# A change to a kernel

A Trainium2 kernel in raw Bass for eight cores. Each change is traced through the code before it is run; then its result is given, and at the end why.

## The inputs

From the reference program:

~~~python
kernel_name = 'mk_seq_preln_d1_jaxref_4096_e9c594'
~~~

The reference program's inputs, by name, type and shape, before any split over the cores:

~~~text
L0_attn_hidden_states: float32 [1, 8192, 4096]
L0_attn_Wq: float32 [4096, 4096]
L0_attn_Wk: float32 [4096, 1024]
L0_attn_Wv: float32 [4096, 1024]
L0_attn_Wo: float32 [4096, 4096]
L0_ffn_qw_gate: int32 [11008, 4096]
L0_ffn_qw_up: int32 [11008, 4096]
L0_ffn_qw_down: int32 [4096, 11008]
L0_ffn_s_gate: float32 [11008, 32]
L0_ffn_z_gate: float32 [11008, 32]
L0_ffn_s_up: float32 [11008, 32]
L0_ffn_z_up: float32 [11008, 32]
L0_ffn_s_down: float32 [4096, 86]
L0_ffn_z_down: float32 [4096, 86]
~~~

## The kernel

This version passes the check below. Parts that the changes do not touch are left out, as marked.

~~~python
import math
import numpy as np
import ml_dtypes
import concourse.bass as bass
import concourse.mybir as mybir
from concourse.bass_utils import run_bass_kernel_spmd
F32 = mybir.dt.float32
BF16 = mybir.dt.bfloat16
I32 = mybir.dt.int32
AF = mybir.ActivationFunctionType
ALU = mybir.AluOpType
AX = mybir.AxisListType
NCORES = 8
S = 8192
H = 4096
TOK = 1024
HALO = 512
LTOK = TOK + HALO
NHT = H // 128
NH = 32
NKV = 8
HD = 128
GQ = NH // NKV
II = 11008
NIT = II // 128
SCALE = 1.0 / math.sqrt(HD)
EPS = 1e-5
THETA = 10000.0
KB = 1024
SBUF_BASE = 16512
NEG = -1e30
NKVS = 2 * NKV
NSL = NKVS + NH + 32
NRING = NSL - 4
STEPS = [(s, c) for c in range(3) for s in range(3)]
STEPS += [(s, c) for s in range(3, NKVS) for c in range(3)]
NST = len(STEPS)
EV = [("t", t) for t in range(4)]
EV += [("s", 0), ("t", 4), ("s", 1), ("t", 5), ("s", 2), ("t", 6), ("t", 7)]
EV += [("s", 3), ("t", 8), ("s", 4), ("t", 9), ("s", 5), ("t", 10), ("t", 11)]
EV += [("s", i) for i in range(6, NST)]
NAS = NKV * 8 * GQ
FILL = [(tt, dt) for lo, hi in ((0, 16), (16, 28)) for tt in range(2) for dt in range(lo, hi)]
FILL += [(tt, dt) for tt in range(2, 6) for dt in range(28)]
FILL += [(tt, dt) for lo, hi in ((0, 8), (8, 28)) for tt in (6, 7) for dt in range(lo, hi)]
NPRE = 32
PT = [32, 32, 22]
P0 = [0, 32, 64]
DCH = [[(0, 16), (16, 32)], [(0, 16), (16, 32)], [(0, 16), (16, 22)]]
DSUB = [[(0, 32)], [(0, 32)], [(0, 16), (16, 20), (20, 22)]]
CW = 16 * 128
NQ = 4
NB = 5
WHERE = []
# ... lines 55 to 57 left out
NCH = len(WHERE)
def gu_chunk(j, c):
    r = min(j // 32, 2)
    return r * NHT * 2 + j * 4 + c
def dn_chunk(m, c):
    return sum(PT[:m // NHT + 1]) * 4 + m * 2 + c
def cv(buf, a, b):
    return buf.ap().rearrange("p (k i) -> p k i", i=128)[:, a:b, :]
def pt_bank(n):
    return n % 5 % 2
ROW_BUF = [(0, 1), (1, 1), (4, 1), (5, 1), (2, 1), (3, 1), (0, 2), (1, 2), (2, 2), (3, 2), (0, 3), (1, 3)]
def row_of(t):
    return HALO + t * 128 if t < 8 else (t - 8) * 128
def first_token(c):
    return (c + 1) % 3 * 512
def fill_at(u):
    return 13 * u // 2
def k_steps(n):
    return len([1 for s, _ in STEPS[:n] if s % 2 == 0])
def v_steps(n):
    return len([1 for s, _ in STEPS[:n] if s % 2 == 1])
def build_program():
    nc = bass.Bass("TRN2", target_bir_lowering=False)
    def dram_in(name, shape, dt):
        return nc.dram_tensor(name, list(shape), dt, kind="ExternalInput").ap()
    def sb(name, shape, dtype, off):
        return nc.alloc_sbuf_tensor_at(name, shape, dtype, offset=SBUF_BASE + int(off))
    def sem(name):
        return nc.alloc_semaphore(name)
    x0s = dram_in("x0s", [LTOK, H], F32)
# ... lines 88 to 96 left out
    y_t = nc.dram_tensor("y_t", [H, TOK], F32, kind="ExternalOutput").ap()
    scr_x1 = nc.dram_tensor("scr_x1", [TOK, H], BF16, kind="Internal").ap()
    scr_xt = nc.dram_tensor("scr_xt", [NHT, 128, 4, 256], BF16, kind="Internal").ap()
    scr_y = [nc.dram_tensor(f"scr_y{r}", [H, TOK], F32, kind="Internal").ap() for r in range(2)]
    OFF_C = 0
    OFF_M = 12 * KB
    OFF_A = 13.5 * KB
    OFF_SL = 77.5 * KB
    OFF_R = 149.5 * KB
    OFF_W = 181.5 * KB
    tabk = sb("tabk", [128, 2 * LTOK], F32, OFF_C)
    tabq = sb("tabq", [128, 2 * TOK], F32, OFF_C)
    masks = sb("masks", [128, 768], BF16, OFF_C + 8 * KB)
    diag = [sb(f"diag{i}", [128, 128], BF16, OFF_C + 10 * KB + i * 256) for i in range(4)]
    bst2 = sb("bst2", [128, 8 * 48], F32, OFF_C + 10.5 * KB)
    ident = sb("ident", [128, 128], BF16, OFF_M)
    c_zero = sb("c_zero", [128, 1], F32, OFF_M + 256)
    root0 = sb("root0", [128, 1], F32, OFF_M + 1120)
    c_mh = sb("c_mh", [128, 1], F32, OFF_M + 1152)
    c_eps = sb("c_eps", [128, 1], F32, OFF_M + 1088)
# ... lines 117 to 119 left out
    nmx = sb("nmx", [128, 4], F32, OFF_M + 992)
    ssum = sb("ssum", [128, 4], F32, OFF_M + 1024)
    rsum = sb("rsum", [128, 4], F32, OFF_M + 1056)
    xo = sb("xo", [128, NHT * TOK], BF16, OFF_A)
    x1 = sb("x1", [128, 8 * H], BF16, OFF_A)
    x0e = [sb(f"x0e{i}", [128, 512], F32, OFF_A + i * 8 * KB + 6 * KB) for i in range(8)]
    hT = sb("hT", [128, 32 * TOK], BF16, OFF_A)
    kT = [sb(f"kT{g}", [128, LTOK], BF16, OFF_SL + (g + 1) * 8 * KB) for g in range(NKV)]
    vB = [sb(f"vB{g}", [128, 12 * 128], BF16, OFF_SL + (g + 1) * 8 * KB + 3 * KB) for g in range(NKV)]
# ... lines 129 to 135 left out
    x0st += [sb(f"x0st{i + 2}", [128, H], F32, OFF_R + i * 16 * KB) for i in range(2)]
    x0st += [sb(f"x0st{i + 4}", [128, H], F32, OFF_A + 32 * KB + i * 16 * KB) for i in range(2)]
    rt2q = sb("rt2q", [128, 512], F32, OFF_SL + 70 * KB)
    x0c = [sb(f"x0c{i}", [128, 512], F32, OFF_SL + 64 * KB + i * 2 * KB) for i in range(4)]
    xh = sb("xh", [128, NHT * HALO], BF16, OFF_R)
    qT = [sb(f"qT{i}", [128, GQ * TOK], BF16, OFF_R + i * 8 * KB) for i in range(2)]
    probs = [sb(f"probs{i}", [128, 640], BF16, OFF_R + 16 * KB + i * 1280) for i in range(3)]
    pT = [sb(f"pT{i}", [128, 2560], BF16, OFF_R + 16 * KB + 3840 + i * 5 * KB) for i in range(2)]
    rt1q = sb("rt1q", [128, 512], F32, OFF_R + 16 * KB + 3840 + 10 * KB)
    wl = [sb(f"wl{i}", [128, H], BF16, OFF_R + i * 8 * KB) for i in range(4)]
    w = [sb(f"w{i}", [128, H], BF16, OFF_W + i * 8 * KB) for i in range(3)]
    o_qw = [OFF_W, OFF_W + 8 * KB, OFF_R, OFF_R + 8 * KB]
    o_wb = [OFF_W + 16 * KB] + [OFF_R + 16 * KB + i * 4 * KB for i in range(4)]
    qw = [sb(f"qw{i}", [128, CW], I32, o_qw[i]) for i in range(NQ)]
    qf = [sb(f"qf{i}", [128, CW], F32, o_qw[i]) for i in range(NQ)]
# ... lines 151 to 159 left out
    def psum(name, shape, dtype):
        return nc.psum_tensor(name, shape, dtype)
# ... lines 162 to 171 left out
        ps = [s0, s1]
        pr = [b0, b1]
# ... lines 174 to 202 left out
    v_k = sem("v_k")
    a_vt = sem("a_vt")
    t_vt = sem("t_vt")
    v_v = sem("v_v")
    t_q = sem("t_q")
    v_rq = sem("v_rq")
    v_q = sem("v_q")
    t_s = sem("t_s")
    v_mx = sem("v_mx")
    a_ex = sem("a_ex")
    v_rc = sem("v_rc")
    v_dg = sem("v_dg")
    t_tb = sem("t_tb")
    a_pe = sem("a_pe")
    t_pv = sem("t_pv")
    v_at = sem("v_at")
    x0_ld = [sem(f"x0_ld{i}") for i in range(4)]
    xe_ld = sem("xe_ld")
    t_po = sem("t_po")
    v_po = sem("v_po")
    t_wf = sem("t_wf")
    t_wo = sem("t_wo")
# ... lines 225 to 252 left out
    attnT3 = attnT.ap().rearrange("p (h t) -> p h t", t=TOK)
    def xn_dst(t, q):
        if t >= 8:
            return xh3[:, 8 * q:8 * q + 8, (t - 8) * 128:(t - 7) * 128]
        return xo4[:, t // 4, 8 * q:8 * q + 8, t % 4 * 128:(t % 4 + 1) * 128]
    def eight(buf):
        return buf.ap().rearrange("p (k t) -> p k t", t=128)
    def xn_chunk(ht, c):
        if c == 2:
            return xh[:, ht * HALO:(ht + 1) * HALO]
        return xo[:, (c * NHT + ht) * 512:(c * NHT + ht + 1) * 512]
    def load_gu_chunk(sync, n):
        r, _, tile, c = WHERE[n]
        j = P0[r] + tile
        if c == 0:
            sync.dma_start(szg[j % 2][:], szgu_in[j]).then_inc(sg_ld[j % 2], 16)
        sync.dma_start(qw[n % NQ][:], qgu_in[j, c // 2, :, (c % 2) * CW:(c % 2 + 1) * CW]
                       ).then_inc(qw_ld[n % NQ], 16)
    def sp_prog(sync):
        sync.dma_start(ident[:], id_in[:]).then_inc(i_ld, 16)
        for t in range(12):
            b = ROW_BUF[t][0]
            if t >= 6:
                sync.wait_ge(a_n, t - 5 if t < 8 else t - 3)
            if t == 0:
                sync.dma_start(x0st[b][:, 0:2048], x0s[row_of(t):row_of(t) + 128, 0:2048]
# ... lines 279 to 281 left out
                continue
            sync.dma_start(x0st[b][:], x0s[row_of(t):row_of(t) + 128, :]).then_inc(x_ld[b], 16)
            if t == 4:
                sync.dma_start(tabk[:], csk_in[:]).then_inc(k_ld, 16)
        sync.wait_ge(v_k, 3 * NKV)
        sync.dma_start(tabq[:], csq_in[:]).then_inc(q_ld, 16)
        sync.dma_start(masks[:], mk_in[:]).then_inc(q_ld, 16)
        sync.wait_ge(t_q, 2 * NH)
        for tt in range(8):
            sync.dma_start(x0e[tt][:], x0s[HALO + tt * 128:HALO + (tt + 1) * 128, 0:512]
                           ).then_inc(xe_ld, 16)
        sync.wait_ge(v_at, 64)
        for i in range(4):
            sync.dma_start(x0c[i][:], x0s[HALO + i * 128:HALO + (i + 1) * 128, 512:1024]
                           ).then_inc(x0_ld[i], 16)
        for i in range(64):
            oc, tt = i // 8, i % 8
            sync.wait_ge(v_o, i + 1)
            sync.dma_start(scr_x1[tt * 128:(tt + 1) * 128, oc * 512:(oc + 1) * 512],
                           x1[:, tt * H + oc * 512:tt * H + (oc + 1) * 512]
# ... lines 302 to 307 left out
            if i == 55:
                load_gu_chunk(sync, 0)
                load_gu_chunk(sync, 1)
        sync.wait_ge(t_o, 64)
        for n in range(2, NCH):
            r, down, tile, c = WHERE[n]
            if n >= NQ:
                sync.wait_ge(v_w, n - NQ + 1)
            if not down:
                j = P0[r] + tile
                if c == 0 and j >= 2:
                    sync.wait_ge(v_w, gu_chunk(j - 2, 3) + 1)
                load_gu_chunk(sync, n)
            else:
# ... lines 322 to 330 left out
    def row_transposes(tensor, t):
        tensor.wait_ge(a_n, t + 1)
        for q in range(4):
            if t >= 1 and q == 0:
                tensor.wait_ge(v_t, t)
            elif t >= 1:
                tensor.wait_ge(a_t, 3 * (t - 1) + q)
            for i in range(8):
                ht = 8 * q + i
                mm = tensor.transpose(ptr[q][:, i * 128:(i + 1) * 128],
                                      xnst[t % 2][:, ht * 128:(ht + 1) * 128], ident[:])
            mm.then_inc(t_t, 1)
    def kv_step(tensor, i):
# ... lines 344 to 352 left out
        for ht in range(NHT):
            mm = tensor.matmul(pkv[i % 3][:], w[s % 3][:, ht * 128:(ht + 1) * 128], xn_chunk(ht, c),
                               start=(ht == 0), stop=(ht == NHT - 1))
        mm.then_inc(t_kv, 1)
    def v_transposes(tensor, i):
        iv = v_steps(i)
        tensor.wait_ge(a_vt, iv + 1)
        if iv >= 1:
            tensor.wait_ge(v_v, iv)
        for b in range(4):
            mm = tensor.transpose(pvt[:, b * 128:(b + 1) * 128],
                                  vt[iv % 2][:, b * 128:(b + 1) * 128], ident[:])
        mm.then_inc(t_vt, 1)
    def q_part(tensor, e, lo, hi):
        k, h = e // 4, e // 8
        n = NKVS + h
        if e % 4 == 0 and lo == 0:
            if e % 8 == 0:
                tensor.wait_ge(w_ld[n % 3], 16 * (n // 3 + 1))
            if k >= 2:
                tensor.wait_ge(v_rq, 3 * (k - 1))
        for i in range(lo, hi):
            ht = 8 * (e % 4) + i
            mm = tensor.matmul(pq[k % 2][:], w[n % 3][:, ht * 128:(ht + 1) * 128],
                               xn_chunk(ht, k % 2), start=(ht == 0), stop=(ht == NHT - 1))
        if e % 4 == 3 and hi == 8:
            mm.then_inc(t_q, 1)
    def scores(tensor, s):
        g, qt, hh = s // 32, s // 4 % 8, s % 4
        tensor.wait_ge(v_q, 2 * (4 * g + hh) + qt // 4 + 1)
        if s >= 2:
            tensor.wait_ge(a_ex, s - 1)
        p = ps[s % 2]
        qq = qT[g % 2][:, hh * TOK + qt * 128:hh * TOK + (qt + 1) * 128]
        k0 = qt * 128
        wd = 128 if qt >= 4 else 128 * (4 - qt)
        m0 = 128 if qt >= 4 else 256
        tensor.matmul(p[:, 0:512], qq, kT[g][:, k0:k0 + 512], start=True, stop=False)
        tensor.matmul(p[:, 0:wd], ident[:], masks[:, m0:m0 + wd], start=False, stop=True)
        tensor.matmul(p[:, 512:640], qq, kT[g][:, k0 + 512:k0 + 640], start=True, stop=False)
        tensor.matmul(p[:, 512:640], ident[:], masks[:, 0:128],
                      start=False, stop=True).then_inc(t_s, 1)
    def p_transposes(tensor, s):
        tensor.wait_ge(v_dg, s + 1)
        for j in range(5):
            b = 5 * s + j
            idx, i = b // 20, b // 4 % 5
            if b % 4 == 0:
                if i >= 2:
                    tensor.wait_ge(a_pe, 5 * idx + i - 1)
                elif idx >= 1 and i == 0:
                    tensor.wait_ge(a_pe, 5 * idx)
                elif idx >= 1:
                    tensor.wait_ge(v_at, idx)
            tensor.matmul(pr[pt_bank(b // 4)][:, b % 4 * 128:(b % 4 + 1) * 128],
                          probs[s % 3][:, j * 128:(j + 1) * 128], diag[s % 4][:],
                          start=True, stop=True).then_inc(t_tb, 1)
    def attend(tensor, idx):
        g, qt = idx // 8, idx % 8
        tensor.wait_ge(a_pe, 5 * idx + 5)
        p4 = pT[idx % 2].ap().rearrange("p (h j q) -> p h j q", h=GQ, j=5)
        for j in range(5):
            mm = tensor.matmul(pr[1][:], vB[g][:, (qt + j) * 128:(qt + j + 1) * 128], p4[:, :, j, :],
                               start=(j == 0), stop=(j == 4))
        mm.then_inc(t_pv, 1)
    def wo_part(tensor, lo, hi):
        for i in range(lo, hi):
            tt, dt = FILL[i]
            if dt == 0 and tt < 2:
                tensor.wait_ge(v_at, 48)
                tensor.wait_ge(v_rq, 3 * (2 * NH - 1 + tt))
            elif dt == 0:
                tensor.wait_ge(v_po, tt - 1)
            n = NKVS + NH + dt // 8
            if tt == 0 and dt == 24:
                tensor.wait_ge(v_at, 56)
                tensor.wait_ge(wl_ld[0], 16)
            elif tt == 0 and dt % 8 == 0:
                tensor.wait_ge(w_ld[n % 3], 16 * (n // 3 + 1))
            buf = w[n % 3] if dt < 24 else wl[0]
            mm = tensor.matmul(pq[tt % 2][:], attnT[:, dt * TOK + tt * 128:dt * TOK + (tt + 1) * 128],
                               buf[:, dt % 8 * 512:(dt % 8 + 1) * 512],
                               start=(dt == 0), stop=(dt == 27))
            if dt == 27:
                mm.then_inc(t_po, 1)
            elif tt == 7 and dt == 7:
                mm.then_inc(t_wf, 1)
    def x1_transposes(tensor, tt):
        for q in range(4):
            tensor.wait_ge(a_n2 if q < 2 else v_n2, tt + 1)
            if tt == 7 and q >= 2:
                tensor.wait_ge(v_o, 64)
            elif tt >= 1:
                tensor.wait_ge(v_t2 if q % 2 == 0 else a_t2, 2 * (tt - 1) + q // 2 + 1)
            for i in range(8):
                ht = 8 * q + i
                mm = tensor.transpose(ptn[tt][q][:, i * 128:(i + 1) * 128],
                                      x1[:, tt * H + ht * 128:tt * H + (ht + 1) * 128], ident[:])
            mm.then_inc(t_t2, 1)
    def last_tile(tensor, pst):
        for hf in range(2):
            for k in range(PT[2]):
                n = NCH - 2 + k // 16
                mm = tensor.matmul(pst[:, hf * 512:(hf + 1) * 512],
                                   wb[n % NB][:, k % 16 * 128:(k % 16 + 1) * 128],
                                   hT[:, k * TOK + hf * 512:k * TOK + (hf + 1) * 512],
                                   start=(k == 0), stop=(k == PT[2] - 1))
            mm.then_inc(t_w, 1)
    def pe_prog(tensor):
        tensor.wait_ge(i_ld, 16)
# ... lines 463 to 478 left out
        for s in range(NAS):
            e = NPRE + s
            u = e - 8 * NH
            scores(tensor, s)
            if e < 8 * NH:
                q_part(tensor, e, 0, 4)
            else:
                wo_part(tensor, fill_at(u), fill_at(u) + 3)
            if s >= 5 and s % 4 == 1:
                attend(tensor, s // 4 - 1)
            elif s >= 1:
                p_transposes(tensor, s - 1)
            if e < 8 * NH:
                q_part(tensor, e, 4, 8)
            else:
                wo_part(tensor, fill_at(u) + 3, fill_at(u + 1))
            if s >= 5 and s % 4 == 1:
                p_transposes(tensor, s - 1)
        wo_part(tensor, fill_at(32), fill_at(32) + 6)
        p_transposes(tensor, NAS - 1)
        wo_part(tensor, fill_at(32) + 6, len(FILL))
        attend(tensor, NAS // 4 - 1)
        tensor.wait_ge(v_at, 64)
        for tt in range(8):
            if tt < 2:
                tensor.wait_ge(v_po, 7 + tt)
            for dt in range(28, NHT):
                mm = tensor.matmul(po[tt][:], attnT[:, dt * TOK + tt * 128:dt * TOK + (tt + 1) * 128],
                                   wl[0][:, dt % 8 * 512:(dt % 8 + 1) * 512],
                                   start=(dt == 28), stop=(dt == NHT - 1))
            mm.then_inc(t_o, 1)
        for oc in range(1, 7):
            for kq in range(4):
                n = NKVS + NH + 4 * oc + kq
                tensor.wait_ge(w_ld[(n - 1) % 3], 16 * ((n - 1) // 3 + 1))
                for tt in range(8):
# ... lines 515 to 522 left out
                    if kq == 3:
                        mm.then_inc(t_o, 1)
                    elif tt == 7:
                        mm.then_inc(t_wo, 1)
        for i in range(4):
            tensor.wait_ge(wl_ld[i], 32 if i == 0 else 16)
        for tt in range(8):
# ... lines 530 to 610 left out
    def row_evict(vector, t):
        vector.wait_ge(t_t, 4 * t + 1)
        if t == 8:
            vector.wait_ge(a_n, 10)
        vector.tensor_copy(xn_dst(t, 0), eight(ptr[0])).then_inc(v_t, 1)
    def k_evict(vector, i):
# ... lines 617 to 621 left out
        c0 = first_token(c)
        vector.tensor_tensor(rt1k[0:64, :], p[64:128, :], tabk[0:64, LTOK + c0:LTOK + c0 + 512],
                             ALU.mult).then_inc(v_rk, 1)
        vector.tensor_tensor(rt1k[64:128, :], p[0:64, :], tabk[64:128, LTOK + c0:LTOK + c0 + 512],
                             ALU.mult).then_inc(v_rk, 1)
        vector.tensor_tensor(rt2k[:, :], p[:, :], tabk[:, c0:c0 + 512], ALU.mult).then_inc(v_rk, 1)
        vector.wait_ge(v_rk, 3 * (n + 1))
        vector.tensor_tensor(kT[s // 2][:, c0:c0 + 512], rt2k[:, :], rt1k[:, :],
                             ALU.add).then_inc(v_k, 1)
    def v_evict(vector, i):
        s, c = STEPS[i]
        iv = v_steps(i)
        vector.wait_ge(t_vt, iv + 1)
        c0 = first_token(c)
        vector.tensor_copy(vB[s // 2][:, c0:c0 + 512], pvt[:, 0:512]).then_inc(v_v, 1)
    def q_rope(vector, k, part):
        h, ch = k // 2, k % 2
        c0 = ch * 512
        p = pq[k % 2]
        if part == 0:
            vector.wait_ge(t_q, k + 1)
            vector.wait_ge(v_q, k)
            vector.tensor_tensor(rt1q[0:64, :], p[64:128, :], tabq[0:64, TOK + c0:TOK + c0 + 512],
                                 ALU.mult).then_inc(v_rq, 1)
        elif part == 1:
            vector.tensor_tensor(rt1q[64:128, :], p[0:64, :], tabq[64:128, TOK + c0:TOK + c0 + 512],
                                 ALU.mult).then_inc(v_rq, 1)
        elif part == 2:
            vector.tensor_tensor(rt2q[:, :], p[:, :], tabq[:, c0:c0 + 512], ALU.mult).then_inc(v_rq, 1)
        else:
            vector.wait_ge(v_rq, 3 * (k + 1))
            if h >= 8:
                vector.wait_ge(t_s, 32 * (h // 4 - 1))
            col = h % 4 * TOK + c0
            vector.tensor_tensor(qT[h // 4 % 2][:, col:col + 512], rt2q[:, :], rt1q[:, :],
                                 ALU.add).then_inc(v_q, 1)
    def diagonal(vector, s):
        vector.wait_ge(a_ex, s + 1)
        if s >= 4:
            vector.wait_ge(t_tb, 5 * (s - 3))
        vector.reciprocal(rsum[:, s % 4:s % 4 + 1], ssum[:, s % 4:s % 4 + 1]).then_inc(v_rc, 1)
        vector.wait_ge(v_rc, s + 1)
        vector.tensor_scalar(diag[s % 4][:], ident[:], rsum[:, s % 4:s % 4 + 1], None,
                             ALU.mult).then_inc(v_dg, 1)
    def attn_evict(vector, idx):
        g, qt = idx // 8, idx % 8
        vector.wait_ge(t_pv, idx + 1)
        vector.tensor_copy(attnT3[:, g * GQ:(g + 1) * GQ, qt * 128:(qt + 1) * 128],
                           pr[1].ap().rearrange("p (h q) -> p h q", h=GQ)).then_inc(v_at, 1)
    def wo_evict(vector, tt):
        vector.wait_ge(t_po, tt + 1)
        if tt == 0:
            vector.wait_ge(xe_ld, 128)
        vector.tensor_tensor(x0e[tt][:], pq[tt % 2][:], x0e[tt][:], ALU.add).then_inc(v_po, 1)
    def x1_evict(vector, i):
        oc, tt = i // 8, i % 8
        blk = x1[:, tt * H + oc * 512:tt * H + (oc + 1) * 512]
        vector.wait_ge(t_o, i + 1)
        if oc >= 1:
            vector.wait_ge(x0_ld[i % 4], 16 * (i // 4 - 1))
        else:
            vector.wait_ge(v_po, tt + 1)
        vector.tensor_tensor(blk, po[tt if oc < 7 else tt % 2][:],
                             x0c[i % 4][:] if oc >= 1 else x0e[tt][:], ALU.add).then_inc(v_o, 1)
        vector.wait_ge(v_o, i + 1)
        vector.bn_stats(bst2[:, tt * 48 + oc * 6:tt * 48 + oc * 6 + 6], blk).then_inc(v_os, 1)
    def x1_stats(vector, tt):
        st = mv2[tt]
        vector.wait_ge(v_os, 56 + tt + 1)
        vector.bn_aggr(st[:, 0:2], bst2[:, tt * 48:(tt + 1) * 48]).then_inc(v_s2, 1)
    def x1_norm(vector, tt):
        st = mv2[tt]
        vector.wait_ge(a_sq, 1 + tt + 1)
        vector.reciprocal(st[:, 2:3], st[:, 2:3]).then_inc(v_s2, 1)
        vector.wait_ge(v_s2, 3 * tt + 2)
        vector.tensor_scalar(st[:, 3:4], st[:, 0:1], st[:, 2:3], -1.0,
                             ALU.mult, ALU.mult).then_inc(v_s2, 1)
        vector.wait_ge(v_s2, 3 * tt + 3)
        vector.wait_ge(x_st, 56 * 16)
        vector.wait_ge(xl_st[tt], 16)
        half = x1[:, tt * H + 2048:(tt + 1) * H]
        vector.tensor_scalar(half, half, st[:, 2:3], st[:, 3:4], ALU.mult, ALU.add).then_inc(v_n2, 1)
    def x2_evict(vector, tt):
        for q in (0, 2):
            vector.wait_ge(t_t2, 4 * tt + q + 1)
            vector.tensor_copy(x2nT3[:, 8 * q:8 * q + 8, tt * 128:(tt + 1) * 128],
                               eight(ptn[tt][q])).then_inc(v_t2, 1)
# ... lines 709 to 738 left out
    def dve_prog(vector):
# ... lines 740 to 756 left out
            if kind == "s" and i >= 2 and STEPS[i - 2][0] % 2 == 1:
                v_evict(vector, i - 2)
            late = [i] if kind == "s" else []
        v_evict(vector, NST - 2)
        vector.wait_ge(q_ld, 32)
        for k in range(NPRE // 4 - 1):
            for part in range(4):
                q_rope(vector, k, part)
            if k == 0:
                v_evict(vector, NST - 1)
        vector.wait_ge(i_ld, 16)
        for s in range(NAS):
            if s >= 1:
                diagonal(vector, s - 1)
            vector.wait_ge(t_s, s + 1)
            vector.tensor_reduce(nmx[:, s % 4:s % 4 + 1], ps[s % 2][:, 0:640],
                                 axis=AX.X, op=ALU.max, negate=True).then_inc(v_mx, 1)
            k = NPRE // 4 - 1 + s // 4
            if k < 2 * NH:
                q_rope(vector, k, s % 4)
            if s >= 5 and s % 4 == 1:
                attn_evict(vector, s // 4 - 1)
            u = NPRE + s - 8 * NH
            if u >= 1:
                for i in range(fill_at(u - 1), fill_at(u)):
                    if FILL[i][1] == 27:
                        wo_evict(vector, FILL[i][0])
        diagonal(vector, NAS - 1)
        wo_evict(vector, 6)
        wo_evict(vector, 7)
        attn_evict(vector, NAS // 4 - 1)
        for i in range(56):
            x1_evict(vector, i)
        for tt in range(8):
            if tt == 4:
                dequantize(vector, 0)
            x1_evict(vector, 56 + tt)
# ... lines 794 to 799 left out
        for n in range(1, NCH + NB):
            if n >= NCH + NB - 2:
# ... lines 802 to 808 left out
                vector.tensor_tensor(yo[m % 2][:, cols], pp[(NHT - 1) % 4][:, cols],
                                     yi[m % 2][:, cols], ALU.add).then_inc(v_y, 1)
            elif n >= NB:
                r, down, tile, c = WHERE[n - NB]
                if not down and c == 3:
# ... lines 814 to 816 left out
                    vector.tensor_tensor(hT[:, tile * TOK:(tile + 1) * TOK], sil[j % 2][:],
                                         pp[2 * (tile % 2) + 1][:], ALU.mult).then_inc(v_h, 1)
                    if r == 0:
                        vector.wait_ge(xr_ld[j % 2], (j // 2 + 1) * 16)
# ... lines 821 to 825 left out
                if down and c == 1:
# ... lines 827 to 833 left out
                    if r == 0:
                        vector.tensor_tensor(
                            yo[m % 2].ap().rearrange("p (t a i) -> p t a i", a=4, i=32),
                            pp[tile % 4].ap().rearrange("p (t a i) -> p t a i", a=4, i=32),
                            yib[m % 2].ap().rearrange("p (a t i) -> p t a i", a=4, i=32),
                            ALU.add).then_inc(v_y, 1)
                    else:
                        vector.tensor_tensor(yo[m % 2][:], pp[tile % 4][:], yi[m % 2][:],
                                             ALU.add).then_inc(v_y, 1)
            if n < NCH:
                dequantize(vector, n)
    def row_normalize(scalar, t):
        st = mv[t % 2]
        scalar.wait_ge(g_b, 3 * t + 3)
        if t >= 2:
            scalar.wait_ge(t_t, 4 * (t - 1))
        scalar.activation(xnst[t % 2][:], x0st[ROW_BUF[t][0]][:], AF.Identity, bias=st[:, 3:4],
                          scale=st[:, 2:3]).then_inc(a_n, 1)
    def xt_load(scalar, m):
        scalar.dma_start(xr[m % 2].ap().rearrange("p (t h) -> p t h", h=128),
                         scr_x1.rearrange("(t p) h -> p t h", p=128)[:, :, m * 128:(m + 1) * 128]
                         ).then_inc(xr_ld[m % 2], 16)
    def xt_store(scalar, m):
        scalar.wait_ge(v_xt, m + 1)
        for a in range(4):
            scalar.dma_start(scr_xt[m, :, a, :].rearrange("(b h) x -> h b x", b=4),
                             xq[m % 2][a * 32:(a + 1) * 32, :].rearrange("h (b x) -> h b x", b=4)
                             ).then_inc(xt_st[m % 2], 16)
    def act_prog(scalar):
        scalar.wait_ge(v_pre, 1)
        row_normalize(scalar, 0)
        late = None
        for kind, i in EV:
            if kind == "t":
                if i + 1 < 12 and i % 4 != 3:
# ... lines 869 to 871 left out
                for q in (1, 2, 3):
                    scalar.wait_ge(t_t, 4 * i + q + 1)
                    scalar.activation(xn_dst(i, q), eight(ptr[q]), AF.Copy).then_inc(a_t, 1)
                if i + 1 < 12 and i % 4 == 3:
                    row_normalize(scalar, i + 1)
            if late is not None:
                iv = v_steps(late)
                scalar.wait_ge(t_kv, late + 1)
                if iv >= 2:
                    scalar.wait_ge(t_vt, iv - 1)
                scalar.activation(vt[iv % 2][:], pkv[late % 3][:], AF.Copy).then_inc(a_vt, 1)
            late = i if kind == "s" and STEPS[i][0] % 2 == 1 else None
        iv = v_steps(late)
        scalar.wait_ge(t_kv, late + 1)
        scalar.wait_ge(t_vt, iv - 1)
        scalar.activation(vt[iv % 2][:], pkv[late % 3][:], AF.Copy).then_inc(a_vt, 1)
        nb = 0
        for s in range(NAS + 1):
            if s < NAS:
                scalar.wait_ge(v_mx, s + 1)
                if s >= 3:
                    scalar.wait_ge(t_tb, 5 * (s - 2))
                if s >= 4:
                    scalar.wait_ge(v_dg, s - 3)
                scalar.activation(probs[s % 3][:], ps[s % 2][:, 0:640], AF.Exp,
                                  bias=nmx[:, s % 4:s % 4 + 1],
                                  accum_out=ssum[:, s % 4:s % 4 + 1]).then_inc(a_ex, 1)
            while 4 * nb + 4 <= 5 * s:
                idx = nb // 5
                scalar.wait_ge(t_tb, 4 * nb + 4)
                if idx >= 2:
                    scalar.wait_ge(t_pv, idx - 1)
                scalar.activation(pT[idx % 2][:, nb % 5 * 512:(nb % 5 + 1) * 512], pr[pt_bank(nb)][:],
                                  AF.Copy).then_inc(a_pe, 1)
                nb += 1
        scalar.wait_ge(v_at, 64)
        scalar.activation(root0[:], c_zero[:], AF.Sqrt, bias=c_eps[:]).then_inc(a_sq, 1)
        scalar.wait_ge(x_st, 56 * 16)
        for tt in range(9):
            if tt < 8:
                scalar.wait_ge(v_s2, 3 * tt + 1)
                scalar.activation(mv2[tt][:, 2:3], mv2[tt][:, 1:2], AF.Sqrt,
                                  bias=c_eps[:]).then_inc(a_sq, 1)
            if tt >= 1:
                for q in (1, 3):
                    scalar.wait_ge(t_t2, 4 * (tt - 1) + q + 1)
                    scalar.activation(x2nT3[:, 8 * q:8 * q + 8, (tt - 1) * 128:tt * 128],
                                      eight(ptn[tt - 1][q]), AF.Copy).then_inc(a_t2, 1)
            if tt < 8:
                half = x1[:, tt * H:tt * H + 2048]
                scalar.wait_ge(v_s2, 3 * tt + 3)
                scalar.wait_ge(xl_st[tt], 16)
                scalar.activation(half, half, AF.Identity, bias=mv2[tt][:, 3:4],
                                  scale=mv2[tt][:, 2:3]).then_inc(a_n2, 1)
        xt_load(scalar, 0)
        xt_load(scalar, 1)
        for r in range(3):
            for tile in range(PT[r]):
# ... lines 930 to 935 left out
                scalar.activation(sil[j % 2][:], pp[2 * (tile % 2)][:], AF.Silu,
                                  bias=c_zero[:]).then_inc(a_si, 1)
                if r == 0 and tile >= 1:
                    xt_store(scalar, tile - 1)
# ... lines 940 to 968 left out
        for i in range(2):
            scalar.wait_ge(y_st[i], (3 * NHT // 2 + i) * 16)
    def row_scale(gpsimd, t):
        st = mv[t % 2]
        gpsimd.wait_ge(v_b, 2 * t + 2)
        gpsimd.tensor_tensor(st[:, 1:2], st[:, 1:2], c_eps[:], ALU.add).then_inc(g_b, 1)
        gpsimd.wait_ge(g_b, 3 * t + 1)
        gpsimd.tensor_tensor(st[:, 2:3], st[:, 1:2], c_mh[:], ALU.pow).then_inc(g_b, 1)
        gpsimd.wait_ge(g_b, 3 * t + 2)
        gpsimd.tensor_scalar(st[:, 3:4], st[:, 0:1], st[:, 2:3], -1.0,
                             ALU.mult, ALU.mult).then_inc(g_b, 1)
    def pool_prog(gpsimd):
        gpsimd.wait_ge(v_pre, 1)
        for t in range(12):
            row_scale(gpsimd, t)
            if t in (1, 2, 4):
                n = t // 2 if t > 1 else 0
                gpsimd.wait_ge(a_n, t)
                gpsimd.dma_start(w[n][:], w_in[n]).then_inc(w_ld[n], 16)
        for n in range(3, NSL):
            m = n - 3
            if n >= NRING:
                if n == NRING:
                    gpsimd.wait_ge(v_at, 64)
                    gpsimd.wait_ge(t_o, 8)
                gpsimd.dma_start(wl[n - NRING][:], w_in[n]).then_inc(wl_ld[n - NRING], 16)
                continue
            if n == NKVS + NH + 3:
                gpsimd.wait_ge(t_s, 32 * (NKV - 1))
                gpsimd.dma_start(wl[0][:], w_in[n]).then_inc(wl_ld[0], 16)
                continue
            slot = n if n < NKVS + NH + 3 else n - 1
            if m >= NKVS + NH + 4:
                oc, kq = (m - NKVS - NH) // 4, (m - NKVS - NH) % 4
                if kq < 3:
                    gpsimd.wait_ge(t_wo, 3 * oc + kq - 2)
                else:
                    gpsimd.wait_ge(t_o, 8 * oc + 8)
            elif n == NKVS + NH + 4:
                gpsimd.wait_ge(t_wf, 1)
            elif m >= NKVS + NH:
                gpsimd.wait_ge(t_po, 8)
            elif m >= NKVS:
                gpsimd.wait_ge(t_q, 2 * (m - NKVS) + 2)
            else:
                gpsimd.wait_ge(t_kv, STEPS.index((m, 2)) + 1)
            gpsimd.dma_start(w[slot % 3][:], w_in[n]).then_inc(w_ld[slot % 3], 16)
    with nc.Block() as block:
        block.sync(sp_prog)
        block.tensor(pe_prog)
        block.vector(dve_prog)
        block.scalar(act_prog)
        block.gpsimd(pool_prog)
    nc.finalize()
    return nc
_CACHE = {}
# ... lines 1025 to 1032 left out
    def cols(w):
        return w.reshape(NHT, 128, -1, 128).transpose(2, 1, 0, 3).reshape(-1, 128, H)
# ... lines 1035 to 1041 left out
    idx = np.concatenate([
        p[None, :] * 64 + np.arange(64)[:, None],
        8192 + p[None, :] * 16 + np.arange(16)[:, None],
        10240 + p[None, :] * 4 + np.arange(4)[:, None],
        10752 + p[None, :] * 2 + np.arange(2)[:, None]])
    runs = [p // 2, 64 + p // 8, 80 + p // 32, 84 + p // 64]
    def gu(q):
        q = np.asarray(q, dtype=np.int32)[idx.reshape(-1)].reshape(NIT, 128, 128, NHT)
        return q.transpose(0, 2, 3, 1).reshape(NIT, 128, NHT * 128)
    def gu_s(s):
        s = np.asarray(s, dtype=np.float32)[idx.reshape(-1)].reshape(NIT, 128, 32)
        return np.repeat(s.transpose(0, 2, 1), 4, axis=1)
# ... lines 1054 to 1067 left out
    ident = np.eye(128, dtype=np.float32).astype(ml_dtypes.bfloat16)
# ... lines 1069 to 1074 left out
        lo = c * TOK - HALO
# ... lines 1076 to 1098 left out
def kernel(**inputs):
    if "nc" not in _CACHE:
        _CACHE["nc"] = build_program()
    nc = _CACHE["nc"]
    in_maps = _host_inputs(inputs)
    res = run_bass_kernel_spmd(nc, in_maps, core_ids=list(range(NCORES)))
    parts = [np.asarray(res.results[c]["y_t"], dtype=np.float32).reshape(32, 128, TOK)
             .transpose(2, 1, 0).reshape(TOK, H) for c in range(NCORES)]
    return np.concatenate(parts, axis=0).reshape(1, S, H)
~~~

## The check

Each version is built for the chip and then run in the instruction-level simulator with its race detector on. The run must end, and the outputs must be finite and agree with the reference within bounds. A version can fail by a data race, a semaphore race, a deadlock, NaN or inf, wrong values, a read of memory that it has not written, or a refusal by the build. The simulator fills memory that was never written with NaN and refuses most reads of bytes that still belong to an earlier tile. The race detector takes semaphore waits and drains, with what follows from them, as order. Queue order serves between TensorE's matmuls and transposes, except in the row-tile case below; on another engine it does not order a compute instruction's write after an earlier compute instruction's read, whatever the distance. It also counts as data races, when nothing orders them, two engines on one PSUM bank and 32-partition quadrant, reads included; two matmuls from different row tiles of one tiling mode into one bank and quadrant; and two Pool instructions in which different Q7 cores both read or both write the same 16 partitions, the cores being counted from each operand's start partition. A wait on an engine's compute instruction covers its earlier compute instructions. Most reads of SBUF or PSUM bytes last written under another tensor's name are refused, padding included.

## Change 1, to the kernel above

~~~diff
--- before.py
+++ after.py
@@ -40,7 +40,7 @@
 EV += [("s", 3), ("t", 8), ("s", 4), ("t", 9), ("s", 5), ("t", 10), ("t", 11)]
 EV += [("s", i) for i in range(6, NST)]
 NAS = NKV * 8 * GQ
-FILL = [(tt, dt) for lo, hi in ((0, 16), (16, 28)) for tt in range(2) for dt in range(lo, hi)]
+FILL = [(tt, dt) for lo, hi in ((0, 16), (16, 24), (24, 28)) for tt in range(2) for dt in range(lo, hi)]
 FILL += [(tt, dt) for tt in range(2, 6) for dt in range(28)]
 FILL += [(tt, dt) for lo, hi in ((0, 8), (8, 28)) for tt in (6, 7) for dt in range(lo, hi)]
 NPRE = 32
@@ -63,8 +63,6 @@
     return sum(PT[:m // NHT + 1]) * 4 + m * 2 + c
 def cv(buf, a, b):
     return buf.ap().rearrange("p (k i) -> p k i", i=128)[:, a:b, :]
-def pt_bank(n):
-    return n % 5 % 2
 ROW_BUF = [(0, 1), (1, 1), (4, 1), (5, 1), (2, 1), (3, 1), (0, 2), (1, 2), (2, 2), (3, 2), (0, 3), (1, 3)]
 def row_of(t):
     return HALO + t * 128 if t < 8 else (t - 8) * 128
@@ -107,7 +105,6 @@
     tabk = sb("tabk", [128, 2 * LTOK], F32, OFF_C)
     tabq = sb("tabq", [128, 2 * TOK], F32, OFF_C)
     masks = sb("masks", [128, 768], BF16, OFF_C + 8 * KB)
-    diag = [sb(f"diag{i}", [128, 128], BF16, OFF_C + 10 * KB + i * 256) for i in range(4)]
     bst2 = sb("bst2", [128, 8 * 48], F32, OFF_C + 10.5 * KB)
     ident = sb("ident", [128, 128], BF16, OFF_M)
     c_zero = sb("c_zero", [128, 1], F32, OFF_M + 256)
@@ -139,9 +136,10 @@
     x0c = [sb(f"x0c{i}", [128, 512], F32, OFF_SL + 64 * KB + i * 2 * KB) for i in range(4)]
     xh = sb("xh", [128, NHT * HALO], BF16, OFF_R)
     qT = [sb(f"qT{i}", [128, GQ * TOK], BF16, OFF_R + i * 8 * KB) for i in range(2)]
-    probs = [sb(f"probs{i}", [128, 640], BF16, OFF_R + 16 * KB + i * 1280) for i in range(3)]
-    pT = [sb(f"pT{i}", [128, 2560], BF16, OFF_R + 16 * KB + 3840 + i * 5 * KB) for i in range(2)]
-    rt1q = sb("rt1q", [128, 512], F32, OFF_R + 16 * KB + 3840 + 10 * KB)
+    probs = [sb(f"probs{i}", [128, 640], BF16, OFF_C + 9.5 * KB + i * 1280) for i in range(2)]
+    tq = [sb(f"tq{i}", [128, 1280], BF16, OFF_R + 16 * KB + i * 2560) for i in range(2)]
+    pT = [sb(f"pT{i}", [128, 2560], BF16, OFF_R + 21 * KB + i * 5 * KB) for i in range(2)]
+    rt1q = sb("rt1q", [128, 512], F32, OFF_W + 24 * KB)
     wl = [sb(f"wl{i}", [128, H], BF16, OFF_R + i * 8 * KB) for i in range(4)]
     w = [sb(f"w{i}", [128, H], BF16, OFF_W + i * 8 * KB) for i in range(3)]
     o_qw = [OFF_W, OFF_W + 8 * KB, OFF_R, OFF_R + 8 * KB]
@@ -206,16 +204,16 @@
     v_v = sem("v_v")
     t_q = sem("t_q")
     v_rq = sem("v_rq")
-    v_q = sem("v_q")
+    g_q = sem("g_q")
     t_s = sem("t_s")
     v_mx = sem("v_mx")
     a_ex = sem("a_ex")
     v_rc = sem("v_rc")
-    v_dg = sem("v_dg")
-    t_tb = sem("t_tb")
-    a_pe = sem("a_pe")
+    a_nm = sem("a_nm")
+    v_tb = sem("v_tb")
+    p_ld = [sem(f"p_ld{i}") for i in range(4)]
     t_pv = sem("t_pv")
-    v_at = sem("v_at")
+    a_at = sem("a_at")
     x0_ld = [sem(f"x0_ld{i}") for i in range(4)]
     xe_ld = sem("xe_ld")
     t_po = sem("t_po")
@@ -286,11 +284,23 @@
         sync.wait_ge(v_k, 3 * NKV)
         sync.dma_start(tabq[:], csq_in[:]).then_inc(q_ld, 16)
         sync.dma_start(masks[:], mk_in[:]).then_inc(q_ld, 16)
-        sync.wait_ge(t_q, 2 * NH)
-        for tt in range(8):
-            sync.dma_start(x0e[tt][:], x0s[HALO + tt * 128:HALO + (tt + 1) * 128, 0:512]
-                           ).then_inc(xe_ld, 16)
-        sync.wait_ge(v_at, 64)
+        for p in range(NAS // 2):
+            if p == (8 * NH - NPRE) // 2:
+                sync.wait_ge(t_q, 2 * NH)
+                for tt in range(8):
+                    sync.dma_start(x0e[tt][:], x0s[HALO + tt * 128:HALO + (tt + 1) * 128, 0:512]
+                                   ).then_inc(xe_ld, 16)
+            sync.wait_ge(v_tb, 2 * p + 2)
+            if p >= 4:
+                sync.wait_ge(t_pv, p // 2 - 1)
+            src = tq[p % 2].ap().rearrange("p (h b x) -> p h b x", h=2, b=4)
+            dst = pT[p // 2 % 2].ap().rearrange("p (h a x) -> p h a x", h=GQ, a=4)
+            h0 = p % 2 * 2
+            for a in range(4):
+                for b in range(4):
+                    sync.dma_start(dst[b * 32:(b + 1) * 32, h0:h0 + 2, a, :],
+                                   src[a * 32:(a + 1) * 32, :, b, :]).then_inc(p_ld[p % 4], 16)
+        sync.wait_ge(a_at, 64)
         for i in range(4):
             sync.dma_start(x0c[i][:], x0s[HALO + i * 128:HALO + (i + 1) * 128, 512:1024]
                            ).then_inc(x0_ld[i], 16)
@@ -379,7 +389,7 @@
             mm.then_inc(t_q, 1)
     def scores(tensor, s):
         g, qt, hh = s // 32, s // 4 % 8, s % 4
-        tensor.wait_ge(v_q, 2 * (4 * g + hh) + qt // 4 + 1)
+        tensor.wait_ge(g_q, 2 * (4 * g + hh) + qt // 4 + 1)
         if s >= 2:
             tensor.wait_ge(a_ex, s - 1)
         p = ps[s % 2]
@@ -392,40 +402,28 @@
         tensor.matmul(p[:, 512:640], qq, kT[g][:, k0 + 512:k0 + 640], start=True, stop=False)
         tensor.matmul(p[:, 512:640], ident[:], masks[:, 0:128],
                       start=False, stop=True).then_inc(t_s, 1)
-    def p_transposes(tensor, s):
-        tensor.wait_ge(v_dg, s + 1)
-        for j in range(5):
-            b = 5 * s + j
-            idx, i = b // 20, b // 4 % 5
-            if b % 4 == 0:
-                if i >= 2:
-                    tensor.wait_ge(a_pe, 5 * idx + i - 1)
-                elif idx >= 1 and i == 0:
-                    tensor.wait_ge(a_pe, 5 * idx)
-                elif idx >= 1:
-                    tensor.wait_ge(v_at, idx)
-            tensor.matmul(pr[pt_bank(b // 4)][:, b % 4 * 128:(b % 4 + 1) * 128],
-                          probs[s % 3][:, j * 128:(j + 1) * 128], diag[s % 4][:],
-                          start=True, stop=True).then_inc(t_tb, 1)
     def attend(tensor, idx):
         g, qt = idx // 8, idx % 8
-        tensor.wait_ge(a_pe, 5 * idx + 5)
-        p4 = pT[idx % 2].ap().rearrange("p (h j q) -> p h j q", h=GQ, j=5)
+        for p in (2 * idx, 2 * idx + 1):
+            tensor.wait_ge(p_ld[p % 4], 256 * (p // 4 + 1))
+        if idx >= 2:
+            tensor.wait_ge(a_at, idx - 1)
+        p5 = pT[idx % 2].ap().rearrange("p (h a j i) -> p h a j i", h=GQ, a=4, j=5)
         for j in range(5):
-            mm = tensor.matmul(pr[1][:], vB[g][:, (qt + j) * 128:(qt + j + 1) * 128], p4[:, :, j, :],
-                               start=(j == 0), stop=(j == 4))
+            mm = tensor.matmul(pr[idx % 2][:], vB[g][:, (qt + j) * 128:(qt + j + 1) * 128],
+                               p5[:, :, :, j, :], start=(j == 0), stop=(j == 4))
         mm.then_inc(t_pv, 1)
     def wo_part(tensor, lo, hi):
         for i in range(lo, hi):
             tt, dt = FILL[i]
             if dt == 0 and tt < 2:
-                tensor.wait_ge(v_at, 48)
+                tensor.wait_ge(a_at, 48)
                 tensor.wait_ge(v_rq, 3 * (2 * NH - 1 + tt))
             elif dt == 0:
                 tensor.wait_ge(v_po, tt - 1)
             n = NKVS + NH + dt // 8
             if tt == 0 and dt == 24:
-                tensor.wait_ge(v_at, 56)
+                tensor.wait_ge(a_at, 56)
                 tensor.wait_ge(wl_ld[0], 16)
             elif tt == 0 and dt % 8 == 0:
                 tensor.wait_ge(w_ld[n % 3], 16 * (n // 3 + 1))
@@ -484,21 +482,16 @@
                 q_part(tensor, e, 0, 4)
             else:
                 wo_part(tensor, fill_at(u), fill_at(u) + 3)
-            if s >= 5 and s % 4 == 1:
-                attend(tensor, s // 4 - 1)
-            elif s >= 1:
-                p_transposes(tensor, s - 1)
+            if s >= 10 and s % 4 == 2:
+                attend(tensor, s // 4 - 2)
             if e < 8 * NH:
                 q_part(tensor, e, 4, 8)
             else:
                 wo_part(tensor, fill_at(u) + 3, fill_at(u + 1))
-            if s >= 5 and s % 4 == 1:
-                p_transposes(tensor, s - 1)
-        wo_part(tensor, fill_at(32), fill_at(32) + 6)
-        p_transposes(tensor, NAS - 1)
-        wo_part(tensor, fill_at(32) + 6, len(FILL))
+        wo_part(tensor, fill_at(32), len(FILL))
+        attend(tensor, NAS // 4 - 2)
         attend(tensor, NAS // 4 - 1)
-        tensor.wait_ge(v_at, 64)
+        tensor.wait_ge(a_at, 64)
         for tt in range(8):
             if tt < 2:
                 tensor.wait_ge(v_po, 7 + tt)
@@ -640,7 +633,7 @@
         p = pq[k % 2]
         if part == 0:
             vector.wait_ge(t_q, k + 1)
-            vector.wait_ge(v_q, k)
+            vector.wait_ge(g_q, k)
             vector.tensor_tensor(rt1q[0:64, :], p[64:128, :], tabq[0:64, TOK + c0:TOK + c0 + 512],
                                  ALU.mult).then_inc(v_rq, 1)
         elif part == 1:
@@ -648,26 +641,20 @@
                                  ALU.mult).then_inc(v_rq, 1)
         elif part == 2:
             vector.tensor_tensor(rt2q[:, :], p[:, :], tabq[:, c0:c0 + 512], ALU.mult).then_inc(v_rq, 1)
-        else:
-            vector.wait_ge(v_rq, 3 * (k + 1))
-            if h >= 8:
-                vector.wait_ge(t_s, 32 * (h // 4 - 1))
-            col = h % 4 * TOK + c0
-            vector.tensor_tensor(qT[h // 4 % 2][:, col:col + 512], rt2q[:, :], rt1q[:, :],
-                                 ALU.add).then_inc(v_q, 1)
-    def diagonal(vector, s):
+    def reciprocal(vector, s):
         vector.wait_ge(a_ex, s + 1)
         if s >= 4:
-            vector.wait_ge(t_tb, 5 * (s - 3))
+            vector.wait_ge(a_nm, s - 3)
         vector.reciprocal(rsum[:, s % 4:s % 4 + 1], ssum[:, s % 4:s % 4 + 1]).then_inc(v_rc, 1)
-        vector.wait_ge(v_rc, s + 1)
-        vector.tensor_scalar(diag[s % 4][:], ident[:], rsum[:, s % 4:s % 4 + 1], None,
-                             ALU.mult).then_inc(v_dg, 1)
-    def attn_evict(vector, idx):
-        g, qt = idx // 8, idx % 8
-        vector.wait_ge(t_pv, idx + 1)
-        vector.tensor_copy(attnT3[:, g * GQ:(g + 1) * GQ, qt * 128:(qt + 1) * 128],
-                           pr[1].ap().rearrange("p (h q) -> p h q", h=GQ)).then_inc(v_at, 1)
+    def block_transpose(vector, s):
+        p = s // 2
+        vector.wait_ge(a_nm, s + 1)
+        if p >= 2 and s % 2 == 0:
+            vector.wait_ge(p_ld[(p - 2) % 4], 256 * ((p - 2) // 4 + 1))
+        col = s % 2 * 640
+        vector.transpose(tq[p % 2][:, col:col + 640].rearrange("p (b j i) -> p b j i", b=4, i=32),
+                         probs[s % 2].ap().rearrange("p (j b k) -> p b j k", j=5, k=32)
+                         ).then_inc(v_tb, 1)
     def wo_evict(vector, tt):
         vector.wait_ge(t_po, tt + 1)
         if tt == 0:
@@ -760,31 +747,29 @@
         v_evict(vector, NST - 2)
         vector.wait_ge(q_ld, 32)
         for k in range(NPRE // 4 - 1):
-            for part in range(4):
+            for part in range(3):
                 q_rope(vector, k, part)
             if k == 0:
                 v_evict(vector, NST - 1)
         vector.wait_ge(i_ld, 16)
         for s in range(NAS):
-            if s >= 1:
-                diagonal(vector, s - 1)
             vector.wait_ge(t_s, s + 1)
             vector.tensor_reduce(nmx[:, s % 4:s % 4 + 1], ps[s % 2][:, 0:640],
                                  axis=AX.X, op=ALU.max, negate=True).then_inc(v_mx, 1)
             k = NPRE // 4 - 1 + s // 4
-            if k < 2 * NH:
+            if k < 2 * NH and s % 4 < 3:
                 q_rope(vector, k, s % 4)
-            if s >= 5 and s % 4 == 1:
-                attn_evict(vector, s // 4 - 1)
+            if s >= 1:
+                block_transpose(vector, s - 1)
+            reciprocal(vector, s)
             u = NPRE + s - 8 * NH
             if u >= 1:
                 for i in range(fill_at(u - 1), fill_at(u)):
                     if FILL[i][1] == 27:
                         wo_evict(vector, FILL[i][0])
-        diagonal(vector, NAS - 1)
+        block_transpose(vector, NAS - 1)
         wo_evict(vector, 6)
         wo_evict(vector, 7)
-        attn_evict(vector, NAS // 4 - 1)
         for i in range(56):
             x1_evict(vector, i)
         for tt in range(8):
@@ -859,6 +844,12 @@
             scalar.dma_start(scr_xt[m, :, a, :].rearrange("(b h) x -> h b x", b=4),
                              xq[m % 2][a * 32:(a + 1) * 32, :].rearrange("h (b x) -> h b x", b=4)
                              ).then_inc(xt_st[m % 2], 16)
+    def attn_evict(scalar, idx):
+        g, qt = idx // 8, idx % 8
+        scalar.wait_ge(t_pv, idx + 1)
+        scalar.activation(attnT3[:, g * GQ:(g + 1) * GQ, qt * 128:(qt + 1) * 128],
+                          pr[idx % 2].ap().rearrange("p (h q) -> p h q", h=GQ),
+                          AF.Copy).then_inc(a_at, 1)
     def act_prog(scalar):
         scalar.wait_ge(v_pre, 1)
         row_normalize(scalar, 0)
@@ -885,26 +876,24 @@
         scalar.wait_ge(t_kv, late + 1)
         scalar.wait_ge(t_vt, iv - 1)
         scalar.activation(vt[iv % 2][:], pkv[late % 3][:], AF.Copy).then_inc(a_vt, 1)
-        nb = 0
-        for s in range(NAS + 1):
-            if s < NAS:
-                scalar.wait_ge(v_mx, s + 1)
-                if s >= 3:
-                    scalar.wait_ge(t_tb, 5 * (s - 2))
-                if s >= 4:
-                    scalar.wait_ge(v_dg, s - 3)
-                scalar.activation(probs[s % 3][:], ps[s % 2][:, 0:640], AF.Exp,
-                                  bias=nmx[:, s % 4:s % 4 + 1],
-                                  accum_out=ssum[:, s % 4:s % 4 + 1]).then_inc(a_ex, 1)
-            while 4 * nb + 4 <= 5 * s:
-                idx = nb // 5
-                scalar.wait_ge(t_tb, 4 * nb + 4)
-                if idx >= 2:
-                    scalar.wait_ge(t_pv, idx - 1)
-                scalar.activation(pT[idx % 2][:, nb % 5 * 512:(nb % 5 + 1) * 512], pr[pt_bank(nb)][:],
-                                  AF.Copy).then_inc(a_pe, 1)
-                nb += 1
-        scalar.wait_ge(v_at, 64)
+        for s in range(NAS):
+            scalar.wait_ge(v_mx, s + 1)
+            if s >= 2:
+                scalar.wait_ge(v_tb, s - 1)
+            if s >= 4:
+                scalar.wait_ge(v_rc, s - 3)
+            scalar.activation(probs[s % 2][:], ps[s % 2][:, 0:640], AF.Exp,
+                              bias=nmx[:, s % 4:s % 4 + 1],
+                              accum_out=ssum[:, s % 4:s % 4 + 1]).then_inc(a_ex, 1)
+            if s >= 11 and s % 4 == 3:
+                attn_evict(scalar, s // 4 - 2)
+            scalar.wait_ge(a_ex, s + 1)
+            scalar.wait_ge(v_rc, s + 1)
+            scalar.activation(probs[s % 2][:], probs[s % 2][:], AF.Identity, bias=c_zero[:],
+                              scale=rsum[:, s % 4:s % 4 + 1]).then_inc(a_nm, 1)
+        attn_evict(scalar, NAS // 4 - 2)
+        attn_evict(scalar, NAS // 4 - 1)
+        scalar.wait_ge(a_at, 64)
         scalar.activation(root0[:], c_zero[:], AF.Sqrt, bias=c_eps[:]).then_inc(a_sq, 1)
         scalar.wait_ge(x_st, 56 * 16)
         for tt in range(9):
@@ -977,6 +966,14 @@
         gpsimd.wait_ge(g_b, 3 * t + 2)
         gpsimd.tensor_scalar(st[:, 3:4], st[:, 0:1], st[:, 2:3], -1.0,
                              ALU.mult, ALU.mult).then_inc(g_b, 1)
+    def q_add(gpsimd, k):
+        h, ch = k // 2, k % 2
+        gpsimd.wait_ge(v_rq, 3 * (k + 1))
+        if h >= 8:
+            gpsimd.wait_ge(t_s, 32 * (h // 4 - 1))
+        col = h % 4 * TOK + ch * 512
+        gpsimd.tensor_tensor(qT[h // 4 % 2][:, col:col + 512], rt2q[:, :], rt1q[:, :],
+                             ALU.add).then_inc(g_q, 1)
     def pool_prog(gpsimd):
         gpsimd.wait_ge(v_pre, 1)
         for t in range(12):
@@ -989,7 +986,7 @@
             m = n - 3
             if n >= NRING:
                 if n == NRING:
-                    gpsimd.wait_ge(v_at, 64)
+                    gpsimd.wait_ge(a_at, 64)
                     gpsimd.wait_ge(t_o, 8)
                 gpsimd.dma_start(wl[n - NRING][:], w_in[n]).then_inc(wl_ld[n - NRING], 16)
                 continue
@@ -1009,10 +1006,13 @@
             elif m >= NKVS + NH:
                 gpsimd.wait_ge(t_po, 8)
             elif m >= NKVS:
+                q_add(gpsimd, 2 * (m - NKVS))
                 gpsimd.wait_ge(t_q, 2 * (m - NKVS) + 2)
             else:
                 gpsimd.wait_ge(t_kv, STEPS.index((m, 2)) + 1)
             gpsimd.dma_start(w[slot % 3][:], w_in[n]).then_inc(w_ld[slot % 3], 16)
+            if NKVS <= m < NKVS + NH:
+                q_add(gpsimd, 2 * (m - NKVS) + 1)
     with nc.Block() as block:
         block.sync(sp_prog)
         block.tensor(pe_prog)
~~~

### Trace

**Step 1. Hunks in order.**
- FILL is split at dt 24 for tt 0 and 1, and `pt_bank` and `diag` go.
- `probs` becomes two buffers at OFF_C + 9.5 KB. `tq` is new at OFF_R + 16 KB. `pT` moves to OFF_R + 21 KB and `rt1q` to OFF_W + 24 KB.
- Semaphores: `g_q`, `a_nm`, `v_tb`, `p_ld[4]`, `a_at` replace `v_q`, `v_dg`, `t_tb`, `a_pe`, `v_at`.
- SP gets 128 rounds of 16 DMAs, tq to pT, with the x0e loads at p = 112.
- PE drops `p_transposes`. `attend` uses `pr[idx % 2]` and runs later.
- DVE gets `reciprocal` and `block_transpose` and loses the RoPE add and the attention evict.
- ACT gets the in-place normalise and `attn_evict`. Pool gets `q_add`.

**Step 2. Space and overlays.** `rt1q` ends at 16512 + 207.5·1024 = 228992 bytes, below 229376 (224 KiB). `tq` is 2·2560 = 5 KB, ending at R+21 KB, and `pT` ends at R+31 KB, inside the 32 KB of OFF_R. `probs` spans 9.5 to 12 KB: `masks` ends at 9.5 KB, `tabq` at 8 KB.

Does `probs` hit live `tabk`? Exp(0) waits `v_mx` 1, a DVE increment issued after every k_evict, and a wait on a compute instruction covers the engine's earlier compute instructions. Does `bst2` (10.5 to 12 KB) hit live `probs`? `bn_stats` follows `t_o`, which follows `a_at` 64, then `t_pv`, `p_ld` and `v_tb` 256. Both are ordered. Lines 129-135 and 151-159 are left out, so other names at OFF_W + 24 KB cannot be checked.

**Step 3. The layout.** The Trainium skill's VectorE page says the DVE transpose works on independent 32×32 blocks. So tq[32a+k, b, j, i] = probs[32a+i, 128j+32b+k]. The DMA `dst[b*32:(b+1)*32, h0:h0+2, a, :]` from `src[a*32:(a+1)*32, :, b, :]` gives pT[32b+k, h, a, j, i] = probs_h[query 32a+i, key 128j+32b+k]. The partition is the key within chunk j, as vB needs. `p5[:, :, :, j, :]` streams 4·4·32 = 512 columns in (h, query) order, matching the evict's `"p (h q)"`. For s = 4·idx+hh, p = 2·idx+hh//2 and h0 = 2·(hh//2), so the heads land right. The input and output patterns are both [128, 4, 5, 32], bf16, in SBUF.

**Step 4. Could `p_ld` be met by the wrong DMAs?** Each round adds 16·16 = 256. Rounds p and p+4 share a semaphore. Round p+4 needs `v_tb` 2p+10, while the transpose of pair p+2 already waited for `256 * ((p - 2) // 4 + 1)` in its own index, which is round p's full count. The two rounds cannot be in flight together. The same wait protects `tq`; the odd s writes behind it in the DVE queue. `pT` reuse: at p = 4, `t_pv` ≥ 1 means attend(0) is done; at p = 127 it is 62, covering attend(61).

**Step 5. The softmax buffers.**
- `probs[s % 2]`: Exp(s) waits `v_tb` s-1, the transpose of s-2, which itself waited `a_nm` s-1.
- Normalise(s) waits its own `a_ex` s+1 and `v_rc` s+1, so the same-engine read of probs and the read of rsum are ordered.
- `ssum`: Exp(s) waits `v_rc` s-3. `rsum`: reciprocal(s) waits `a_nm` s-3.
- `nmx`: reduce(s) follows scores(s), which waited `a_ex` s-1, so the reader of slot s-4 is finished.

**Step 6. PSUM.** `attend` writes `pr[idx % 2]` after `a_at` idx-1, the evict of idx-2. ACT reads it after `t_pv` idx+1. DVE's earlier reads in this region precede `v_tb`, which lies behind attend(0). The later `po` matmuls wait `a_at` 64.

**Step 7. The RoPE hand-over.** `q_rope` part 0 of k waits `g_q` k, so Pool's read of rt1q and rt2q for k-1 is done before either is overwritten. `q_add(k)` waits `v_rq` 3(k+1). The qT overwrite for h = 8 waits `t_s` 32, all scores of group 0. Operands are SBUF only, which Pool requires. `x0c[3]` covers rt2q, but loads after `a_at` 64, behind scores needing `g_q` 64.

Does Pool still issue the weights in time? Head H's weights follow q_add(2H-6), whose last multiply is in DVE iteration 8H-50; PE needs them at s = 8H-32. The `t_s` threshold is at most 8H-56. No cycle. Pool's last adds, k = 62 and 63, belong to m = 47, ahead of the wl[0] load.

**Step 8. Schedule, first trips.** PE s = 10 runs attend(0), needing rounds 0 and 1, hence `v_tb` 4, in DVE iteration 4. ACT s = 11 runs attn_evict(0) after PE s = 10 and exp(11). Normalise(11) follows reciprocal(11), whose DVE iteration first transposes s = 10, already normalised. In general, evict(idx) sits at ACT s = 4·idx+11 and attend(idx) at PE s = 4·idx+10, so ACT waits on work that PE issues before scores(4·idx+11).

**Step 9. Schedule, the fill.** At s = 224, `a_at` 48 needs evict(47), at ACT s = 199. Item (0, 24) is now index 48; fill_at(7) = 45, so it sits in the second part of s = 231. It waits `a_at` 56: evict(55), ACT s = 231, needing attend(55) at PE s = 230 and scores(231), both issued earlier. A cycle was suspected here; the new FILL split avoids it. Index 16, (1, 0), at s = 226 waits `v_rq` 192, DVE iteration 226, after scores(226). wo_evict(0), index 51, falls in iteration 232, with `t_po` 1 coming from PE s = 231. SP's wait for `t_q` 64 at p = 112 follows rounds 0 to 111, enough for attend(55), and PE emits it at s = 223.

**Step 10. The tail.** attend covers 0..61 in the loop (s = 254 gives 61), then 62 and 63; the evicts match, so `a_at` reaches 64. wo_evict(6) and (7) follow the last transpose, which waits `a_nm` 256; ACT gets there after t_pv 62 from s = 254. The final fills need nothing later than `v_po` 6.

**Step 11. attnT placement.** Its definition is in lines not shown. If it overlies kT and vB of earlier groups, `t_pv` idx+1 still covers all earlier PE reads.

**Step 12. Weighing.** No fault was found. The riskiest access is the partition-moving DMA into `pT` on four shared semaphores; `vector.wait_ge(p_ld[(p - 2) % 4], ...)` and `sync.wait_ge(t_pv, p // 2 - 1)` close it. What remains is the unseen neighbour of the new `rt1q` and the builder's view of the 4-D transpose patterns. The forecast is a pass.

Verdict before the run: it passes the check (chance of passing: 82 in 100).

### Result

The version passed the check.

## Why change 1 passed

A near version deadlocked:

~~~text
DeadlockException: Deadlock detected!
simulate(): machine quiescent with 5 timeline(s) still parked — deadlock:
  Core 0: PE waits for ACT, ACT waits for DVE, DVE waits for PE.
  Core 0: PE is stuck at I-10434 (EventSemaphore, just before kernel.py:431): a_at (Sem145) is 55 and must be >= 56. ACT I-38958 (Activation, kernel.py:850) would add 1, but comes 5 instructions after I-38953, where ACT is stuck; 8 more instructions would add to it.
[cut]
~~~

From that version to this one:

~~~diff
--- before.py
+++ after.py
@@ -41,5 +41,5 @@
 EV += [("s", i) for i in range(6, NST)]
 NAS = NKV * 8 * GQ
-FILL = [(tt, dt) for lo, hi in ((0, 16), (16, 28)) for tt in range(2) for dt in range(lo, hi)]
+FILL = [(tt, dt) for lo, hi in ((0, 16), (16, 24), (24, 28)) for tt in range(2) for dt in range(lo, hi)]
 FILL += [(tt, dt) for tt in range(2, 6) for dt in range(28)]
 FILL += [(tt, dt) for lo, hi in ((0, 8), (8, 28)) for tt in (6, 7) for dt in range(lo, hi)]
~~~

The tightest place is the wait `tensor.wait_ge(a_at, 56)` before FILL item (0, 24). It needs `attn_evict(55)`, which ACT issues at s = 231 behind exp(231). That evict needs `attend(55)`, from PE s = 230 between the two `wo_part` calls, and exp(231) needs scores(231).

With the split `(16, 24), (24, 28)`, item (0, 24) is index 48. As fill_at(7) = 45, it opens the second `wo_part` call of s = 231, after `attend(55)` and scores(231) were issued.

The near version's `(16, 28)` makes it index 40. As fill_at(6) = 39, it falls in the first call of s = 230, before `attend(55)`. Its message fits: PE stuck with `a_at` 55, needing 56. The ACT increment five instructions past the stuck one is `attn_evict(55)`, so ACT is likely stuck at `wait_ge(v_mx, 232)`. DVE is then likely waiting for `t_s` 232, from scores(231), which PE has not issued. The eight further increments are evicts 56 to 63.

The kernel before the change used the same `(16, 28)` safely: there `attend(55)` ran at s = 225 and DVE evicted it in iteration 225. The deciding rule: each engine takes its own instructions in program order, so a wait that an engine meets ahead of its own work, on which that wait depends, never ends.

The trace in hindsight. Step 9 decided it: it put item (0, 24) at index 48 in the second part of s = 231, found evict(55) at ACT s = 231, and named the FILL split as what avoids the cycle. The near run confirms that. Recounted: fill_at(7) = 45, `v_rq` 192 in DVE iteration 226, `p_ld` 256 per round, and `rt1q` ending at 228992. Steps 2, 6 and 11 rested partly on left-out lines: neighbours at OFF_W + 24 KB, the definitions of `b0` and `b1`, and `attnT`. The pass settles, for the simulator, the doubt about `rt1q` and that about the 4-D transpose patterns. A run on a chip was not run.

To carry over. When a change delays a producer by several loop trips, recompute the exact trip and the half of that trip at which each interleaved filler wait lands, and check that every instruction of that same engine on which the wait depends, directly or through other engines, is issued before it.
